# Second cross-attention: a new split of the softmax-denominator chunks between GpSimd and TensorE, and a new order for the GpSimd steps of each slot

A Trainium2 kernel in raw Bass, reviewed for correctness before it was run.

## The reference

~~~python
import numpy as np
import jax
import jax.numpy as jnp
def _softmax(x, axis=-1):
    return jax.nn.softmax(x, axis=axis)
def _gelu(x):
    return jax.nn.gelu(x, approximate=True)
def _silu(x):
    return jax.nn.silu(x)
def _sigmoid(x):
    return jax.nn.sigmoid(x)
def _layernorm(x, axis=-1, eps=1e-05):
    m = jnp.mean(x, axis=axis, keepdims=True)
    v = jnp.var(x, axis=axis, keepdims=True)
    return (x - m) / jnp.sqrt(v + eps)
def _scatter_add(tgt, idx, src, axis=0):
    return tgt.at[idx].add(src)
def _segment_sum(src, seg, n):
    return jax.ops.segment_sum(src, seg, n)
kernel_name = 'mk_flamingo_gated_d2_seqx_r4_22df6d'
def setup_inputs(seed: int=0):
    np.random.seed(seed)
    _w = jnp.asarray
    def _rec_inputs():
        import jax
        import jax.numpy as jnp
        _rk = jax.random.key(seed)
        x = -0.000125 + 0.9999 * jax.random.normal(jax.random.fold_in(_rk, 1), (4, 512, 512), jnp.float32)
        _lenS = 512 - jax.random.randint(jax.random.fold_in(_rk, 7), (4,), 0, max(1, 512 // 4) + 1, jnp.int32)
        _lenS2 = 1601 - jax.random.randint(jax.random.fold_in(_rk, 8), (4,), 0, max(1, 1601 // 4) + 1, jnp.int32)
        _ctx_2048P = jax.random.normal(jax.random.fold_in(_rk, 11), (4, 16, 512), jnp.float32)
        _ctx_2048c = jax.random.dirichlet(jax.random.fold_in(_rk, 511), 0.3 * jnp.ones((16,), jnp.float32), (4, 1601))
        _ctx_2048t = jnp.einsum('bsk,bkd->bsd', _ctx_2048c, _ctx_2048P)
        _ctx_2048t = _ctx_2048t * jax.lax.rsqrt(jnp.mean(jnp.square(_ctx_2048t)) + 1e-12) * 0.953939
        ctx_2048 = -0.000514642 + 1.00011 * (_ctx_2048t + 0.3 * jax.random.normal(jax.random.fold_in(_rk, 611), (4, 1601, 512), jnp.float32))
        _validS = jnp.arange(512)[None, :] < _lenS[:, None]
        _validS2 = jnp.arange(1601)[None, :] < _lenS2[:, None]
        _causal = jnp.tril(jnp.ones((512, 512), dtype=bool))
        mask_BxS2_bk0 = jnp.logical_not(jnp.broadcast_to(_validS2[:, :], (4, 1601)))
        _g = jax.random.normal(jax.random.fold_in(_rk, 9001), (2, 2), jnp.float32)
        _g = jnp.sign(_g) * jnp.maximum(jnp.abs(_g), 1.0) + (_g == 0) * 1.0
        g_xattn = _g[0]
        g_ffn = _g[1]
        return (x, ctx_2048, mask_BxS2_bk0, g_xattn, g_ffn)
    x, ctx_2048, mask_BxS2_bk0, g_xattn, g_ffn = _rec_inputs()
    def _L0_xattn_setup():
        import jax, jax.numpy as jnp
        import numpy as np
        key = jax.random.key(seed)
        k1, k2, k3 = jax.random.split(key, 3)
        B, S, D, M = (8, 512, 512, 128)
        hidden_states = jax.random.normal(k1, (B, S, D), dtype=jnp.float32)
        memory_tokens = jax.random.normal(k2, (B, M, D), dtype=jnp.float32)
        memory_mask = jax.random.randint(k3, (B, M), 0, 2).astype(jnp.bool_)
        return {'hidden_states': hidden_states, 'memory_tokens': memory_tokens, 'memory_mask': memory_mask}
    _L0_xattn_all = _L0_xattn_setup()
    _L0_xattn_in = {k: v for k, v in _L0_xattn_all.items() if k in ()}
    del _L0_xattn_all
    def _L0_ffn_setup():
        import jax, jax.numpy as jnp
        import numpy as np
        def fwht(x):
            n = x.shape[-1]
            orig_shape = x.shape
            x = x.reshape(-1, n)
            h = 1
            while h < n:
                x = x.reshape(-1, n // (2 * h), 2, h)
                a = x[:, :, 0, :]
                b = x[:, :, 1, :]
                x = jnp.stack([a + b, a - b], axis=2)
                h *= 2
            x = x.reshape(orig_shape)
            return x * (1.0 / jnp.sqrt(jnp.asarray(n, dtype=x.dtype)))
        def act_quant(x, bits):
            qb = 2.0 ** (bits - 1) - 1.0
            scale = qb / jnp.clip(jnp.max(jnp.abs(x), axis=-1, keepdims=True), 1e-05, None)
            q = jnp.clip(jnp.round(x * scale), -qb, qb) / scale
            return x + jax.lax.stop_gradient(q - x)
        def weight_quant(w):
            scale = jnp.clip(jnp.mean(jnp.abs(w)), 1e-05, None)
            q = jnp.clip(jnp.round(w / scale), -1.0, 1.0) * scale
            return w + jax.lax.stop_gradient(q - w)
        def hbitlinear(x, w, bits):
            xh = fwht(x)
            xq = act_quant(xh, bits)
            wq = weight_quant(w)
            return jnp.einsum('bsh,oh->bso', xq, wq)
        key = jax.random.key(seed)
        k1, k2, k3 = jax.random.split(key, 3)
        B, S, H = (4, 512, 512)
        I = 1024
        hidden_states = jax.random.normal(k1, (B, S, H), dtype=jnp.float32)
        w_up = jax.random.normal(k2, (I, H), dtype=jnp.float32) * 0.02
        w_down = jax.random.normal(k3, (H, I), dtype=jnp.float32) * 0.02
        return {'hidden_states': hidden_states, 'w_up': w_up, 'w_down': w_down}
    _L0_ffn_all = _L0_ffn_setup()
    _L0_ffn_in = {k: v for k, v in _L0_ffn_all.items() if k in ('w_up', 'w_down')}
    del _L0_ffn_all
    def _L1_xattn_setup():
        import math
        import jax, jax.numpy as jnp
        import numpy as np
        N_HEADS = 16
        key = jax.random.key(seed)
        k1, k2 = jax.random.split(key)
        qkv = jax.random.normal(k1, (2, 256, 512), dtype=jnp.float32)
        y = jax.random.normal(k2, (2, 256, 512), dtype=jnp.float32)
        return {'qkv': qkv, 'y': y}
    _L1_xattn_all = _L1_xattn_setup()
    _L1_xattn_in = {k: v for k, v in _L1_xattn_all.items() if k in ()}
    del _L1_xattn_all
    def _L1_ffn_setup():
        import jax, jax.numpy as jnp
        import numpy as np
        BLOCK_SIZE = 64
        SCALER_BLOCK_SIZE = 64
        NF4 = jnp.array([-1.0, -0.6962, -0.5251, -0.3949, -0.2844, -0.1848, -0.0911, 0.0, 0.0796, 0.1609, 0.2461, 0.3379, 0.4407, 0.5626, 0.723, 1.0], dtype=jnp.bfloat16)
        def nf4_quantize(w):
            flat = w.reshape(-1)
            n_blocks = flat.size // BLOCK_SIZE
            blocks = flat.reshape(n_blocks, BLOCK_SIZE)
            scalers_1 = jnp.max(jnp.abs(blocks), axis=1)
            scaler_mean = scalers_1.mean()
            centered = scalers_1 - scaler_mean
            nsb = n_blocks // SCALER_BLOCK_SIZE
            sb = centered.reshape(nsb, SCALER_BLOCK_SIZE)
            s_absmax = jnp.max(jnp.abs(sb), axis=1, keepdims=True)
            qf = 256.0 / (2.0 * s_absmax)
            q_scalers = jnp.clip(jnp.round(sb * qf), -128, 127).astype(jnp.int8).reshape(-1)
            scaled = (blocks / scalers_1[:, None]).reshape(-1)
            idx = jnp.argmin(jnp.abs(scaled[:, None] - NF4), axis=-1).astype(jnp.uint8)
            packed = idx[::2] << 4 | idx[1::2]
            return (q_scalers, qf[:, 0], scaler_mean, packed)
        def nf4_dequantize(q_scalers, qf, scaler_mean, packed, shape):
            first = NF4[(packed >> 4).astype(jnp.int32)]
            second = NF4[(packed & 15).astype(jnp.int32)]
            nsb = qf.shape[0]
            deq_scalers = (q_scalers.reshape(nsb, SCALER_BLOCK_SIZE) / qf[:, None]).reshape(-1).astype(jnp.bfloat16) + scaler_mean
            rep = jnp.repeat(deq_scalers, BLOCK_SIZE // 2)
            sf = first * rep
            ss = second * rep
            return jnp.stack([sf, ss], axis=-1).reshape(shape)
        def nf4_roundtrip(w):
            return nf4_dequantize(*nf4_quantize(w), w.shape)
        key = jax.random.key(seed)
        k0, k1, k2, k3 = jax.random.split(key, 4)
        d_model, d_ff = (512, 1408)
        x = jax.random.normal(k0, (4, 512, d_model), dtype=jnp.bfloat16)
        weight1 = jax.random.normal(k1, (d_ff, d_model), dtype=jnp.bfloat16) * 0.02
        weight2 = jax.random.normal(k2, (d_ff, d_model), dtype=jnp.bfloat16) * 0.02
        weight3 = jax.random.normal(k3, (d_model, d_ff), dtype=jnp.bfloat16) * 0.02
        return {'x': x, 'weight1': weight1, 'weight2': weight2, 'weight3': weight3}
    _L1_ffn_all = _L1_ffn_setup()
    _L1_ffn_in = {k: v for k, v in _L1_ffn_all.items() if k in ('weight1', 'weight2', 'weight3')}
    del _L1_ffn_all
    return {'x': x, 'ctx_2048': ctx_2048, 'mask_BxS2_bk0': mask_BxS2_bk0, 'g_xattn': g_xattn, 'g_ffn': g_ffn, 'L0_ffn_w_up': _L0_ffn_in['w_up'], 'L0_ffn_w_down': _L0_ffn_in['w_down'], 'L1_ffn_weight1': _L1_ffn_in['weight1'], 'L1_ffn_weight2': _L1_ffn_in['weight2'], 'L1_ffn_weight3': _L1_ffn_in['weight3']}
def reference(x, ctx_2048, mask_BxS2_bk0, g_xattn, g_ffn, L0_ffn_w_up, L0_ffn_w_down, L1_ffn_weight1, L1_ffn_weight2, L1_ffn_weight3):
    import jax
    import jax.numpy as jnp
    def _L0_xattn_ref(hidden_states, memory_tokens, memory_mask):
        import jax, jax.numpy as jnp
        import numpy as np
        B, S, D = hidden_states.shape
        scale = 1.0 / jnp.sqrt(jnp.asarray(D, hidden_states.dtype))
        scores = jnp.einsum('bsd,bmd->bsm', hidden_states, memory_tokens) * scale
        neg_inf = jnp.asarray(-1e+30, scores.dtype)
        scores = jnp.where(memory_mask[:, None, :], scores, neg_inf)
        attn = jax.nn.softmax(scores, axis=-1)
        readout = jnp.einsum('bsm,bmd->bsd', attn, memory_tokens)
        valid_b = jnp.any(memory_mask, axis=-1)
        out = jnp.where(valid_b[:, None, None], readout, jnp.zeros_like(readout))
        return out
    def _L0_ffn_ref(hidden_states, w_up, w_down):
        import jax, jax.numpy as jnp
        import numpy as np
        def fwht(x):
            n = x.shape[-1]
            orig_shape = x.shape
            x = x.reshape(-1, n)
            h = 1
            while h < n:
                x = x.reshape(-1, n // (2 * h), 2, h)
                a = x[:, :, 0, :]
                b = x[:, :, 1, :]
                x = jnp.stack([a + b, a - b], axis=2)
                h *= 2
            x = x.reshape(orig_shape)
            return x * (1.0 / jnp.sqrt(jnp.asarray(n, dtype=x.dtype)))
        def act_quant(x, bits):
            qb = 2.0 ** (bits - 1) - 1.0
            scale = qb / jnp.clip(jnp.max(jnp.abs(x), axis=-1, keepdims=True), 1e-05, None)
            q = jnp.clip(jnp.round(x * scale), -qb, qb) / scale
            return x + jax.lax.stop_gradient(q - x)
        def weight_quant(w):
            scale = jnp.clip(jnp.mean(jnp.abs(w)), 1e-05, None)
            q = jnp.clip(jnp.round(w / scale), -1.0, 1.0) * scale
            return w + jax.lax.stop_gradient(q - w)
        def hbitlinear(x, w, bits):
            xh = fwht(x)
            xq = act_quant(xh, bits)
            wq = weight_quant(w)
            return jnp.einsum('bsh,oh->bso', xq, wq)
        ACT_BITS = 8
        h = hbitlinear(hidden_states, w_up, ACT_BITS)
        h = jnp.square(jax.nn.relu(h))
        out = hbitlinear(h, w_down, ACT_BITS)
        return out
    def _L1_xattn_ref(qkv, y):
        import math
        import jax, jax.numpy as jnp
        import numpy as np
        N_HEADS = 16
        bs, width, length = qkv.shape
        ch = width // N_HEADS
        q = qkv.reshape(bs * N_HEADS, ch, length)
        k = v = y.reshape(bs * N_HEADS, ch, -1)
        scale = 1.0 / math.sqrt(math.sqrt(ch))
        weight = jnp.einsum('bct,bcs->bts', q * scale, k * scale)
        weight = jax.nn.softmax(weight.astype(jnp.float32), axis=-1).astype(weight.dtype)
        a = jnp.einsum('bts,bcs->bct', weight, v)
        return a.reshape(bs, -1, length)
    def _L1_ffn_ref(x, weight1, weight2, weight3):
        import jax, jax.numpy as jnp
        import numpy as np
        BLOCK_SIZE = 64
        SCALER_BLOCK_SIZE = 64
        NF4 = jnp.array([-1.0, -0.6962, -0.5251, -0.3949, -0.2844, -0.1848, -0.0911, 0.0, 0.0796, 0.1609, 0.2461, 0.3379, 0.4407, 0.5626, 0.723, 1.0], dtype=jnp.bfloat16)
        def nf4_quantize(w):
            flat = w.reshape(-1)
            n_blocks = flat.size // BLOCK_SIZE
            blocks = flat.reshape(n_blocks, BLOCK_SIZE)
            scalers_1 = jnp.max(jnp.abs(blocks), axis=1)
            scaler_mean = scalers_1.mean()
            centered = scalers_1 - scaler_mean
            nsb = n_blocks // SCALER_BLOCK_SIZE
            sb = centered.reshape(nsb, SCALER_BLOCK_SIZE)
            s_absmax = jnp.max(jnp.abs(sb), axis=1, keepdims=True)
            qf = 256.0 / (2.0 * s_absmax)
            q_scalers = jnp.clip(jnp.round(sb * qf), -128, 127).astype(jnp.int8).reshape(-1)
            scaled = (blocks / scalers_1[:, None]).reshape(-1)
            idx = jnp.argmin(jnp.abs(scaled[:, None] - NF4), axis=-1).astype(jnp.uint8)
            packed = idx[::2] << 4 | idx[1::2]
            return (q_scalers, qf[:, 0], scaler_mean, packed)
        def nf4_dequantize(q_scalers, qf, scaler_mean, packed, shape):
            first = NF4[(packed >> 4).astype(jnp.int32)]
            second = NF4[(packed & 15).astype(jnp.int32)]
            nsb = qf.shape[0]
            deq_scalers = (q_scalers.reshape(nsb, SCALER_BLOCK_SIZE) / qf[:, None]).reshape(-1).astype(jnp.bfloat16) + scaler_mean
            rep = jnp.repeat(deq_scalers, BLOCK_SIZE // 2)
            sf = first * rep
            ss = second * rep
            return jnp.stack([sf, ss], axis=-1).reshape(shape)
        def nf4_roundtrip(w):
            return nf4_dequantize(*nf4_quantize(w), w.shape)
        w1 = nf4_roundtrip(weight1)
        w2 = nf4_roundtrip(weight2)
        w3 = nf4_roundtrip(weight3)
        a = jnp.einsum('bsd,fd->bsf', x, w1)
        b = jnp.einsum('bsd,fd->bsf', x, w2)
        h = jax.nn.silu(a) * b
        return jnp.einsum('bsf,df->bsd', h, w3)
    x = x + jnp.tanh(g_xattn[0]) * _L0_xattn_ref(_layernorm(x, axis=-1), ctx_2048, mask_BxS2_bk0)
    x = x + jnp.tanh(g_ffn[0]) * _L0_ffn_ref(_layernorm(x, axis=-1), L0_ffn_w_up, L0_ffn_w_down)
    x = x + jnp.tanh(g_xattn[1]) * _L1_xattn_ref(_layernorm(x, axis=-1), ctx_2048)
    x = x + jnp.tanh(g_ffn[1]) * _L1_ffn_ref(_layernorm(x, axis=-1), L1_ffn_weight1, L1_ffn_weight2, L1_ffn_weight3)
    return x
_drawn_inputs = setup_inputs
def setup_inputs(seed=0):
    import zlib
    import numpy as np
    out = dict(_drawn_inputs(seed))
    spreads = {'g_ffn': (-1.0, 0.2)}
    factors = {}
    for name, (base, spread) in spreads.items():
        noise = np.random.default_rng([zlib.crc32(name.encode()), seed]).standard_normal(out[name].shape)
        drawn = base * np.exp(spread * noise) if base else spread * noise
        out[name] = jnp.asarray(drawn.astype(out[name].dtype))
    for name, factor in factors.items():
        out[name] = (out[name] * factor).astype(out[name].dtype)
    return out
~~~

## The kernel before

This version passed the check below.

Parts that the change does not touch are left out, as marked.

~~~python
from contextlib import ExitStack
import numpy as np
import concourse.bass as bass
from concourse import mybir
F32 = mybir.dt.float32
BF16 = mybir.dt.bfloat16
F16 = mybir.dt.float16
F32R = mybir.dt.float32r
U8 = mybir.dt.uint8
ALU = mybir.AluOpType
ACT = mybir.ActivationFunctionType
AX = mybir.AxisListType
P = 128
B, S, D = 4, 512, 512
M = 1601
ST = S // P
DC = D // P
MC = (M + P - 1) // P
ML = M - (MC - 1) * P
EPS = 1e-5
KEY_RANGE = 2.0 ** 13
KEY_SCALE = float(D // 16) ** -0.5
# ... lines 23 to 48 left out
MOMENTS = 6
def cross_attention_0(nc, shared, x_dram, ctx_dram, ctxT_dram, mask_dram, raw_dram, weights_dram, bit_raw_dram, bit_dram):
    X, ident, gates = shared["X"], shared["ident"], shared["gates"]
    with ExitStack() as stack:
        def sb(name, shape, dt=F32):
            return stack.enter_context(nc.sbuf_tensor(name, shape, dt))
        def ps(name, shape):
            return stack.enter_context(nc.psum_tensor(name, shape, F32))
        def sem(name):
            return stack.enter_context(nc.semaphore(name))
        PIECE = (M + 3) // 4
        MP = 4 * PIECE
        SCALE = float(D) ** -0.5
        K = B * ST
        GROUPS = [(0, 4), (4, 8), (8, MC - 1), (MC - 1, MC)]
        C = sb("a_ctx", [P, MC, D])
        CT = sb("a_ctxT", [P, DC, MP])
        BLOCK, SBLOCK = 64, 64
        W = raw_dram[0].shape[0] * raw_dram[0].shape[1] // P
        NB = W // BLOCK
        BLOCKS = NB * P
        QP = BLOCKS // (2 * SBLOCK)
        N = 6
        WP, BP = 3 * W // N, 3 * NB // N
        BITES = 8
        BITES_AT = {3: 4, 4: 3, 5: 4, 6: 3, 7: 4, 8: 4, 9: 4, 10: 3, 11: 4, 12: 4, 13: 4, 14: 4, 15: 3}
        TOPS_AT = {0: [0, 1], 1: [2], 3: [3]}
        for b in range(1, B):
            TOPS_AT.update({4 * b: [4 * b, 4 * b + 1], 4 * b + 1: [4 * b + 2, 4 * b + 3]})
        MAGIC = 1.5 * 2.0 ** 23
# ... lines 79 to 100 left out
        BIT_PIECES = 4
        BIT_COLS = bit_raw_dram[0].shape[0] * bit_raw_dram[0].shape[1] // (P * BIT_PIECES)
        BITS_SUMMED_FROM, BITS_FROM = 1, 8
# ... lines 104 to 110 left out
        flat_in = nc.dram_tensor("a_scalers", [3, BLOCKS], BF16).ap()
        flat_out = nc.dram_tensor("a_scalers_back", [3, BLOCKS], BF16).ap()
        flat_tops = nc.dram_tensor("a_weight_tops", [P, 4], F32).ap()
        flat_ctx_top = nc.dram_tensor("a_ctx_top", [P], F32).ap()
        flat_sums = nc.dram_tensor("a_scaler_sums", [P, 3], F32).ap()
# ... lines 116 to 142 left out
        TP = [ps(f"a_tp{j}", [P, 512]) for j in range(2)]
        O = [ps(f"a_o{j}", [P, 512]) for j in range(2)]
# ... lines 145 to 195 left out
        LN_STEPS = ST + MOMENTS
# ... lines 197 to 274 left out
        def _(pool):
# ... lines 276 to 279 left out
            def clip_bits(m):
# ... lines 281 to 285 left out
                nc.gpsimd.tensor_scalar(bit_out[j][:], bit[j][:], 1.0, None, ALU.min).then_inc(bit_done, 1)
            def normalize(b):
                pool.wait_ge(var_ready, b + 1)
                if b > 0:
# ... lines 290 to 299 left out
            def weigh(n):
                pool.wait_ge(levels_ready, n + 1)
                nc.gpsimd.tensor_tensor(blocks(wr[:, n, :]), blocks(picked[:]), spread(deq[:, n, :]), ALU.mult).then_inc(weight_ready, 1)
            normalize(0)
            normalize(1)
            pool.wait_ge(deq_loaded, 48)
            scale(0)
            for n in range(N):
                if n + 1 < N:
                    scale(n + 1)
                if n in (1, 3):
                    normalize(2 + n // 2)
                weigh(n)
                if n > 1:
# ... lines 314 to 316 left out
        def _(dve):
# ... lines 318 to 440 left out
            for k in range(K):
# ... lines 442 to 462 left out
                for _ in range(BITES_AT.get(k, 0)):
                    bite(*bites.pop(0))
            assert not bites
            add_out(K - 2)
            context_scales()
# ... lines 468 to 635 left out
def ffn_0(nc, shared, bit_dram, had_dram, keys_dram, key_parts_dram):
    X, ident, ident_bf, gates = shared["X"], shared["ident"], shared["ident_bf"], shared["gates"]
    with ExitStack() as stack:
        def sb(name, shape, dt=F32):
            return stack.enter_context(nc.sbuf_tensor(name, shape, dt))
        def ps(name, shape):
            return stack.enter_context(nc.psum_tensor(name, shape, F32))
        def sem(name):
            return stack.enter_context(nc.semaphore(name))
        wuT_dram, wdT_dram = bit_dram
        I = wuT_dram.shape[1]
        IC = I // P
        LEVELS = 1
        SPAN = IC >> LEVELS
        QB = 127.0
        MAGIC = 1.5 * 2.0 ** 23
        SHRINK = 2.0 ** -9
        GROWN = 2.0 ** 18 * float(I) ** -0.5
        LAG = 2
# ... lines 655 to 676 left out
        G, MK = keys_dram.shape[0], keys_dram.shape[2]
        KEYS_FROM, KEY_STEPS = 0, 4
        RESTS_FROM = KEYS_FROM + 2
# ... lines 680 to 683 left out
        Q = 2 * B * ST
# ... lines 685 to 690 left out
        Y = [ps(f"b_y{j}", [P, I]) for j in range(2)]
        T = [ps(f"b_t{j}", [P, I]) for j in range(2)]
# ... lines 693 to 719 left out
        LN_STEPS = ST + MOMENTS
# ... lines 721 to 747 left out
        def _(pool):
# ... lines 749 to 751 left out
            pool.wait_ge(consts_ready, 2)
            def normalize(b):
                pool.wait_ge(var_ready, b + 1)
                if b > 0:
# ... lines 756 to 765 left out
            def transform(k):
# ... lines 767 to 771 left out
                last.then_inc(g_ready, 1)
            normalize(0)
            for b in range(B):
                if b + 1 < B:
                    normalize(b + 1)
                for t in range(ST):
                    transform(b * ST + t)
        @block.vector
        def _(dve):
# ... lines 781 to 843 left out
            for i in range(len(units) + LAG):
                u = units[i] if i < len(units) else None
                v = units[i - LAG] if i >= LAG else None
                if u is not None and u[0] in (0, 2):
                    rest(u)
                alone = v is not None and v[0] == 2 and v[1] == B - 1
                if pending is not None and not alone:
                    quantize(pending)
                    pending = None
                if v is not None and v[0] in (0, 2):
                    scale(v)
                    if pending is not None:
                        quantize(pending)
                    pending = v
                if v is not None and v[0] == 3:
                    add(v)
                if v == (0, 0, ST - 1):
# ... lines 861 to 863 left out
                    layernorm(1)
                if u is not None and u[0] == 1 and u[1] > 0 and u[1] + 1 < B and u[2] == 0:
                    layernorm(u[1] + 1)
                g, step = divmod(i - RESTS_FROM, KEY_STEPS)
# ... lines 868 to 922 left out
                    if u[0] in (0, 2):
                        move(u)
                    elif u[0] == 1:
                        rise(u)
                    if u[0] == 1 and u[2] == 1 and u[1] + 1 < B:
                        normalized(u[1] + 1)
                g, step = divmod(i - KEYS_FROM, KEY_STEPS)
                if 0 <= g < G and step in (0, 2):
                    split_keys(g, step // 2)
                if step == 1 and 1 <= g <= G - 1:
                    store_keys(g - 1)
                    if g + 1 < G:
                        load_keys(g + 1)
            store_keys(G - 1)
            for j in range(2):
                act.wait_ge(k_stored[j], 32 * G // 2)
        @block.tensor
        def _(pe):
            pe.wait_ge(shared["ident_ready"], 1)
            def transposes(u):
                i, (stage, b, t) = quantized[u], u
                if i >= 2:
                    pe.wait_ge(rest_ready, i - 1)
                if stage == 0:
                    pe.wait_ge(xn_ready, tile(u) + 1)
                    src, n = xn[:, t, :], DC
                else:
                    pe.wait_ge(g_ready, tile(u) + 1)
                    src, n = gg[tile(u) % 2][:], IC
                for c in range(n):
                    last = nc.tensor.transpose(T[i % 2][:, c * P:(c + 1) * P], src[:, c * P:(c + 1) * P], ident[:])
                last.then_inc(t_full, 1)
            def products(u):
                i, (stage, b, t) = at[u], u
                if i >= 2:
                    before = units[i - 2]
                    if before[0] in (0, 2):
                        pe.wait_ge(moved, quantized[before] + 1)
                    elif before[0] == 1:
                        pe.wait_ge(relu_done, tile(before) + 1)
                    else:
                        pe.wait_ge(x_added, tile(before) + 1)
                y = Y[i % 2]
                if stage == 0:
                    pe.wait_ge(rest_ready, quantized[u] + 1)
                    pe.wait_ge(had_loaded, 16)
                    for c in range(DC):
                        for part in range(2):
                            last = nc.tensor.matmul(y[:, 0:D], xp[part][:, t, c, :], had[:, c, :], start=c == 0 and part == 0, stop=c == DC - 1 and part == 1)
                elif stage == 1:
                    pe.wait_ge(wu_loaded, 16)
                    pe.wait_ge(turned[1, t], 16 * (b + 1))
                    for half in range(2):
                        cols = slice(half * D, (half + 1) * D)
                        for c in range(DC):
                            last = nc.tensor.matmul(y[:, cols], xqT[:, t, c, :], wuT[:, c, cols], start=c == 0, stop=c == DC - 1)
                elif stage == 2:
                    pe.wait_ge(rest_ready, quantized[u] + 1)
                    for s in range(IC // SPAN):
                        cols = slice(s * SPAN * P, (s + 1) * SPAN * P)
                        for c in range(SPAN):
                            for part in range(2):
                                last = nc.tensor.matmul(y[:, cols], gp[part][:, t, s * SPAN + c, :], had[:, c, 0:SPAN * P],
                                                        start=c == 0 and part == 0, stop=c == SPAN - 1 and part == 1)
                else:
                    pe.wait_ge(wd_loaded, 16)
                    pe.wait_ge(turned[3, t], 16 * (b + 1))
                    for c in range(IC):
                        last = nc.tensor.matmul(y[:, 0:D], hqT[:, t, c, :], wdT[:, c, :], start=c == 0, stop=c == IC - 1)
                last.then_inc(y_full, 1)
            for i in range(len(units) + LAG):
                if i < len(units) and units[i][0] in (0, 2):
                    transposes(units[i])
                if i >= LAG:
                    products(units[i - LAG])
def cross_attention_1(nc, shared, key_parts_dram, values_dram, weights_dram):
    X, ident, gates = shared["X"], shared["ident"], shared["gates"]
    score_scale = shared["ctx_scales"][:, 1:2]
    with ExitStack() as stack:
        def sb(name, shape, dt=F32):
            return stack.enter_context(nc.sbuf_tensor(name, shape, dt))
        def ps(name, shape):
            return stack.enter_context(nc.psum_tensor(name, shape, F32))
        def sem(name):
            return stack.enter_context(nc.semaphore(name))
        H, CH = 4, 32
        G = B * ST
        TB = D // P
        MK = key_parts_dram[0].shape[2]
        PIECE = 402
        STARTS = [0, 400, 800, MK - PIECE]
        KM = 3 * CH
        KA = KM + 1
        ONES = 2.0 ** 9
        RING = 4
        POOLED = [0, 1, 2, 3, 5, 7, 8, 10]
        NP = len(POOLED)
        EXPS, CHUNKS = H * MC, MC
        SUMMED = [c for c in range(MC) if c not in POOLED]
        TURN = 4
        PAIRS = H * TB * 2
        UNITS = PAIRS + 1
        AHEAD, ROWS_AT = PAIRS // 2, 8
        khigh = [sb(f"c_khigh{j}", [P, MK], F16) for j in range(2)]
        xn = sb("c_xn", [P, D])
        qhigh = [sb(f"c_qhigh{j}", [P, D], F16) for j in range(2)]
        qrest = sb("c_qrest", [P, D], F16)
        QZ = [sb(f"c_qdiag{j}", [P, H, D], F16) for j in range(2)]
        K = [sb(f"c_keys{j}", [KA, H, MK], F16) for j in range(2)]
        Q = [sb(f"c_queries{j}", [KA, H, D], F16) for j in range(2)]
        VT = [sb(f"c_VT{j}", [P, MC, P]) for j in range(2)]
        prob = [sb(f"c_prob{j}", [P, H, D]) for j in range(RING)]
        psum4 = sb("c_prob_sum", [P, H, D])
        ones32 = sb("c_ones", [P, CH])
        stats = sb("c_stats", [P, 1, 6])
        mv = sb("c_mean_var", [P, 2])
        nmean = sb("c_nmean", [P, 1])
        ve = sb("c_ve", [P, 1])
        eps = sb("c_eps", [P, 1])
        rstd = sb("c_rstd", [P, 1])
        nshift = sb("c_nshift", [P, 1])
        nhalf = sb("c_nhalf", [P, 1])
        piece_max = [sb(f"c_piece_max{j}", [P, H * TB, 2]) for j in range(2)]
        nmax = sb("c_nmax", [P, TB, H])
        nrow = sb("c_nrow", [H, D], F16)
        rden = sb("c_rden", [P, D])
        taken = sb("c_out_taken", [P, D])
        U = [ps(f"c_unit{j}", [P, 2, 512]) for j in range(2)]
        STp = [ps(f"c_scores{h}", [P, D]) for h in range(2)]
        O = ps("c_out", [P, D])
        DEN = ps("c_den", [P, D])
        k_loaded = [sem(f"c_k_loaded{j}") for j in range(2)]
        v_loaded = [sem(f"c_v_loaded{j}") for j in range(2)]
        consts_ready = sem("c_consts_ready")
        var_ready = sem("c_var_ready")
        rstd_ready = sem("c_rstd_ready")
        xn_ready = sem("c_xn_ready")
        qhigh_ready = sem("c_qhigh_ready")
        qrest_ready = sem("c_qrest_ready")
        stacked = sem("c_stacked")
        diag_loaded = sem("c_diag_loaded")
        unit_full = sem("c_unit_full")
        unit_read = sem("c_unit_read")
        nmax_ready = sem("c_nmax_ready")
        nrow_ready = sem("c_nrow_ready")
        nrow_loaded = sem("c_nrow_loaded")
        scores_ready = sem("c_scores_ready")
        exp_done = sem("c_exp_done")
        pv_done = sem("c_pv_done")
        out_done = sem("c_out_done")
        den_done = sem("c_den_done")
        sums_taken = sem("c_sums_taken")
        rden_ready = sem("c_rden_ready")
        out_taken = sem("c_out_taken")
        gain_ready = sem("c_gain_ready")
        x_added = sem("c_x_added")
        stat_steps = sem("c_stat_steps")
        PARTS = 4
        STACKS, ROWS, DIAGS = 16 * (H * 3 + 3), 16 * H, 16 * H
        EXPS0, PV0, UNITS0, FULL0, SCORES0 = 2, RING, 2, 1, 1
        def wait(eng, signal, value):
            if not isinstance(value, int) or value > 0:
                eng.wait_ge(signal, value)
        def every_slot(eng, slot):
            slot(-1, TURN - 1, False, True, True, True)
            for j in range(TURN):
                slot(j, j, True, True, True, True)
            with eng.Fori(1, G // TURN - 1) as i:
                for j in range(TURN):
                    slot(i * TURN + j, j, True, True, True, True)
            for j in range(TURN):
                g = G - TURN + j
                slot(g, j, True, g < G - 1, g < G - 2, g < G - 3)
        def turn(n, j):
            return n * 8 + 16 - 8 * j
        def place(n, k):
            if isinstance(n, int) and n < 2:
                return n * UNITS + k
            return n * UNITS + k - 1 + (k >= ROWS_AT)
        def rows_place(n):
            if isinstance(n, int) and n in (0, G - 1):
                return place(n, PAIRS - 1) + 1
            return n * UNITS + UNITS + ROWS_AT - 1
        def unit_stream(g, j, main, nxt, more):
            n = g + 1
            if not nxt:
                return []
            first = range(AHEAD, PAIRS) if not isinstance(n, int) or n > 1 else range(PAIRS)
            stream = [("pair", n, j + 1, k) for k in first]
            if more and main:
                stream += [("pair", g + 2, j + 2, k) for k in range(ROWS_AT)]
# ... lines 1114 to 1117 left out
        def bank(unit):
            what, n, j, k = unit
            if not isinstance(n, int):
                n = j + 2 * TURN
            return (rows_place(n) if what == "rows" else place(n, k)) % 2
        block = stack.enter_context(nc.Block())
        @block.sync
        def _(sp):
            def load_keys(n, j):
                if not isinstance(n, int) or n > 1:
                    sp.wait_ge(unit_full, FULL0 + place(n - 2, PAIRS - 1) + 1)
                sp.dma_start(khigh[j][:], key_parts_dram[0][bass.ds(n, 1), :, :].rearrange("o p s -> p (o s)")).then_inc(k_loaded[j], 16)
            def load_values(n, j):
                src = values_dram[bass.ds(n, 1), :, :]
                sp.dma_start(VT[j][:, 0:MC - 1, :], src[:, 0:(MC - 1) * P, :].rearrange("o (c p) k -> p (o c) k", p=P)).then_inc(v_loaded[j], 16)
                sp.dma_start(VT[j][0:ML, MC - 1, :], src[:, (MC - 1) * P:M, :].rearrange("o p k -> p (o k)")).then_inc(v_loaded[j], 16)
            def load_diagonal(n, j):
                sp.wait_ge(qhigh_ready, n + 1)
                if not isinstance(n, int) or n > 1:
                    sp.wait_ge(unit_full, FULL0 + place(n - 2, PAIRS - 1) + 1)
                for h in range(H):
                    head = slice(h * CH, (h + 1) * CH)
                    sp.dma_start(QZ[j][head, h, :], qhigh[j][head, :]).then_inc(diag_loaded, 16)
            load_keys(0, 0)
            load_keys(1, 1)
            sp.wait_ge(consts_ready, 3)
            load_diagonal(0, 0)
            sp.wait_ge(consts_ready, 4)
            def slot(g, j, main, nxt, more, later):
                n, o = g + 1, (j + 1) % 2
                if nxt:
                    sp.wait_ge(qrest_ready, n + 1)
                    if main:
                        sp.wait_ge(scores_ready, SCORES0 + g * EXPS)
                    for part, (k, q) in enumerate(((0, qhigh[o]), (1, qhigh[o]), (0, qrest))):
                        rows = slice(part * CH, (part + 1) * CH)
                        for h in range(H):
                            sp.dma_start(Q[o][rows, h, :], q[h * CH:(h + 1) * CH, :]).then_inc(stacked, 16)
                        src = key_parts_dram[k][bass.ds(n, 1), :, :].rearrange("o (h c) m -> c (o h) m", h=H)
                        sp.dma_start(K[o][rows, :, :], src).then_inc(stacked, 16)
                    if main:
                        sp.wait_ge(pv_done, PV0 + g * CHUNKS)
                    load_values(n, o)
                    sp.wait_ge(stacked, (n + 1) * STACKS)
                if more:
                    if main:
                        load_keys(g + 2, j % 2)
                    load_diagonal(g + 2, j % 2)
                if nxt:
                    sp.wait_ge(nrow_ready, n + 1)
                    for h in range(H):
                        sp.dma_start(Q[o][KM:KA, h, :], nrow[h:h + 1, :]).then_inc(nrow_loaded, 16)
            every_slot(sp, slot)
            for k in range(3):
                sp.dma_start_transpose(shared["turned_weights"][k][:], weights_dram[k]).then_inc(shared["turned_loaded"][k], 16)
        @block.gpsimd
        def _(pool):
            steps = Steps(pool, consts_ready)
            steps.link(pool.memset(nhalf[:], -0.5))
            steps.link(pool.memset(eps[:], EPS))
            def normalize(n):
                pool.wait_ge(var_ready, n + 1)
                wait(pool, xn_ready, n)
                nc.gpsimd.tensor_tensor(ve[:], mv[:, 1:2], eps[:], ALU.add).then_inc(rstd_ready, 1)
                pool.wait_ge(rstd_ready, 3 * n + 1)
                nc.gpsimd.tensor_tensor(rstd[:], ve[:], nhalf[:], ALU.pow).then_inc(rstd_ready, 1)
                pool.wait_ge(rstd_ready, 3 * n + 2)
                nc.gpsimd.tensor_tensor(nshift[:], nmean[:], rstd[:], ALU.mult).then_inc(rstd_ready, 1)
            def rest_of_q(n, j):
                pool.wait_ge(qhigh_ready, n + 1)
                wait(pool, stacked, n * STACKS)
                nc.gpsimd.tensor_tensor(qrest[:], xn[:], qhigh[j][:], ALU.subtract).then_inc(qrest_ready, 1)
            def add_gain(g):
                pool.wait_ge(out_taken, g + 1)
                pool.wait_ge(rden_ready, PARTS * (g + 1))
                nc.gpsimd.tensor_tensor(taken[:], taken[:], rden[:], ALU.mult).then_inc(gain_ready, 1)
                pool.wait_ge(gain_ready, g + 1)
                x = X[:, bass.ds(g, 1), :].rearrange("p o d -> p (o d)")
                nc.gpsimd.tensor_tensor(x, x, taken[:], ALU.add).then_inc(x_added, 1)
            def add_up(g, j, i):
                c = POOLED[i]
                if i == 1:
                    wait(pool, den_done, g)
                else:
                    pool.wait_ge(sums_taken, g * NP + i)
                pool.wait_ge(exp_done, EXPS0 + g * EXPS + H * (c + 1))
                a = prob[(j * MC + POOLED[0]) % RING] if i == 1 else psum4
                nc.gpsimd.tensor_tensor(psum4[:], a[:], prob[(j * MC + c) % RING][:], ALU.add).then_inc(sums_taken, 2 if i == 1 else 1)
            normalize(0)
            steps.link(pool.memset(QZ[0][:], 0.0))
            rest_of_q(0, 0)
            steps.link(pool.memset(QZ[1][:], 0.0))
            normalize(1)
            rest_of_q(1, 1)
            steps.link(pool.memset(ones32[:], 1.0))
            for j in range(2):
                steps.link(pool.memset(K[j][KM:KA, :, :], ONES))
            normalize(2)
            def slot(g, j, main, nxt, more, later):
                if not main:
                    return
                add_up(g, j, 1)
                add_up(g, j, 2)
                add_up(g, j, 3)
                add_up(g, j, 4)
                add_up(g, j, 5)
                if not isinstance(g, int) or g > 0:
                    add_gain(g - 1)
                add_up(g, j, 6)
                if later:
                    normalize(g + 3)
                add_up(g, j, 7)
                if more:
                    rest_of_q(g + 2, j % 2)
            every_slot(pool, slot)
            add_gain(G - 1)
            pool.wait_ge(x_added, G)
        @block.vector
        def _(dve):
            dve.sem_inc(unit_read, UNITS0)
            def moments_begun(n):
                x = X[:, bass.ds(n, 1), :].rearrange("p o d -> p (o d)")
                wait(dve, rstd_ready, 3 * n)
                nc.vector.bn_stats(stats[:, 0, :], x).then_inc(stat_steps, 1)
            def moments_joined(n):
                nc.vector.bn_aggr(mv[:], stats[:, 0, :]).then_inc(stat_steps, 1)
            def moments_done(n):
                dve.wait_ge(stat_steps, 2 * n + 2)
                nc.vector.tensor_scalar(nmean[:], mv[:, 0:1], -1.0, None, ALU.mult).then_inc(var_ready, 1)
            def statistics(n):
                moments_begun(n)
                dve.wait_ge(stat_steps, 2 * n + 1)
                moments_joined(n)
                moments_done(n)
            def maximum(unit):
                what, n, j, k = unit
                dve.wait_ge(unit_full, FULL0 + place(n, k) + 1)
                nc.vector.tensor_reduce(piece_max[j % 2][:, k // 2, k % 2:k % 2 + 1], U[bank(unit)][:, :, 0:PIECE], axis=AX.XY, op=ALU.max).then_inc(unit_read, 1)
                if k == PAIRS - 1:
                    dve.wait_ge(unit_read, UNITS0 + place(n, k) + 1)
                    nc.vector.tensor_reduce(nmax[:].rearrange("p t h -> p h t"), piece_max[j % 2][:].rearrange("p (h t) a -> p h t a", h=H), axis=AX.X,
                                            op=ALU.max, negate=True).then_inc(nmax_ready, 1)
            def keep_rows(unit):
                n = unit[1]
                wait(dve, nrow_loaded, n * ROWS)
                dve.wait_ge(unit_full, FULL0 + rows_place(n) + 1)
                nc.vector.tensor_scalar(nrow[:], U[bank(unit)][0:H, 0, :], 1.0 / ONES, None, ALU.mult).then_inc(unit_read, 1)
                dve.wait_ge(unit_read, UNITS0 + rows_place(n) + 1)
                dve.sem_inc(nrow_ready, 1)
            def finish(g, i):
                cols = slice(i * D // PARTS, (i + 1) * D // PARTS)
                if i == 0:
                    dve.wait_ge(den_done, g + 1)
                    wait(dve, gain_ready, g)
                nc.vector.reciprocal(rden[:, cols], DEN[:, cols]).then_inc(rden_ready, 1)
            statistics(0)
            statistics(1)
            def slot(g, j, main, nxt, more, later):
                before = main and (not isinstance(g, int) or g > 0)
                stream = unit_stream(g, j, main, nxt, more)
                if before and not stream:
                    for i in range(PARTS):
                        finish(g - 1, i)
                for u, unit in enumerate(stream):
                    if before and u in range(3, 3 + 2 * PARTS, 2):
                        finish(g - 1, (u - 3) // 2)
                    if later and unit[2:] == (j + 2, 0):
                        moments_begun(g + 3)
                        dve.wait_ge(stat_steps, 2 * (g + 3) + 1)
                    if unit[0] == "rows":
                        keep_rows(unit)
                    else:
                        maximum(unit)
                    if later and unit[2:] == (j + 2, 0):
                        moments_joined(g + 3)
                    if later and unit[2:] == (j + 2, 2):
                        moments_done(g + 3)
                if not main:
                    statistics(2)
            every_slot(dve, slot)
            for i in range(PARTS):
                finish(G - 1, i)
            dve.wait_ge(rden_ready, PARTS * G)
        @block.scalar
        def _(act):
            act.sem_inc(exp_done, EXPS0)
            def split_queries(n, j):
                act.wait_ge(rstd_ready, 3 * n + 3)
                x = X[:, bass.ds(n, 1), :].rearrange("p o d -> p (o d)")
                wait(act, qrest_ready, n)
                nc.scalar.activation(xn[:], x, ACT.Identity, bias=nshift[:], scale=rstd[:]).then_inc(xn_ready, 1)
                act.wait_ge(xn_ready, n + 1)
                if not isinstance(n, int) or n > 1:
                    act.wait_ge(stacked, (n - 1) * STACKS)
                    act.wait_ge(diag_loaded, (n - 1) * DIAGS)
                nc.scalar.copy(qhigh[j][:], xn[:]).then_inc(qhigh_ready, 1)
            def take_out(g):
                act.wait_ge(out_done, g + 1)
                wait(act, x_added, g)
                nc.scalar.activation(taken[:], O[:], ACT.Copy, scale=gates[:, 1:2]).then_inc(out_taken, 1)
            def exponentials(g, j, c):
                w = P if c < MC - 1 else ML
                for h in range(H):
                    if c == 1 and h == 0 and (not isinstance(g, int) or g > 0):
                        take_out(g - 1)
                    act.wait_ge(scores_ready, SCORES0 + g * EXPS + H * c + h + 1)
                    if h == 0:
                        act.wait_ge(pv_done, PV0 + g * CHUNKS + c - RING + 1)
                        if c >= RING and c - RING in POOLED:
                            act.wait_ge(sums_taken, g * NP + POOLED.index(c - RING) + 1)
                        elif c < RING and c - RING + MC in POOLED:
                            wait(act, sums_taken, (g - 1) * NP + POOLED.index(c - RING + MC) + 1)
                    nc.scalar.activation(prob[(j * MC + c) % RING][0:w, h, :], STp[h % 2][0:w, :], ACT.Exp, scale=score_scale[0:w]).then_inc(exp_done, 1)
            split_queries(0, 0)
            def slot(g, j, main, nxt, more, later):
                if not main:
                    split_queries(1, 1)
                    exponentials(0, 0, 0)
# ... lines 1336 to 1345 left out
        def _(pe):
# ... lines 1347 to 1375 left out
            def out(g, j, c):
# ... lines 1377 to 1384 left out
                if c == MC - 1:
                    last.then_inc(out_done, 1)
                elif c not in SUMMED:
                    last.then_inc(pv_done, 1)
            def den(g, j, c):
# ... lines 1390 to 1396 left out
            def den_of_sum(g):
                pe.wait_ge(sums_taken, (g + 1) * NP)
                for h in range(H):
                    last = nc.tensor.matmul(DEN[h * CH:(h + 1) * CH, :], ones32[:], psum4[:, h, :], start=False, stop=True)
# ... lines 1401 to 1411 left out
            def slot(g, j, main, nxt, more, later):
                stream = unit_stream(g, j, main, nxt, more)
                if not main:
                    for unit in stream:
                        rows(unit) if unit[0] == "rows" else pair(unit)
# ... lines 1417 to 1419 left out
                    return
                before = not isinstance(g, int) or g > 0
                gaps = placed(before)
                free_gaps = H * MC - len(gaps)
# ... lines 1424 to 1445 left out
                ROWS_GAP = 4 + round((AHEAD + ROWS_AT) * H * MC / UNITS)
                for c in range(1, MC + 1):
                    for h in range(H):
# ... lines 1449 to 1452 left out
                        products(4 * c + h)
                if not nxt:
                    den(g, j, MC - 1)
                    den_of_sum(g)
                assert given == len(stream), (given, len(stream))
            every_slot(pe, slot)
def ffn_1(nc, shared, weights_dram, out_dram):
    X, ident, ident_bf, gates = shared["X"], shared["ident"], shared["ident_bf"], shared["gates"]
    with ExitStack() as stack:
        def sb(name, shape, dt=F32):
            return stack.enter_context(nc.sbuf_tensor(name, shape, dt))
        def ps(name, shape):
            return stack.enter_context(nc.psum_tensor(name, shape, F32))
        def sem(name):
            return stack.enter_context(nc.semaphore(name))
        F = weights_dram[0].shape[0]
        FC = F // P
# ... lines 1470 to 1481 left out
        HALF_RANGE = 2.0 ** 14
# ... lines 1483 to 1485 left out
        U = [ps(f"d_u{j}", [P, 2, 512]) for j in range(2)]
        O = [ps(f"d_o{t}", [P, 512]) for t in range(ST)]
# ... lines 1488 to 1502 left out
        UNITS = ST + FC
        LN_STEPS, H_STEPS = ST + MOMENTS, 1
# ... lines 1505 to 1635 left out
def program(nc, x, ctx, mask, g_xattn, g_ffn, w_up, w_down, w1, w2, w3, had, ctxT, keys, values, out, stages="ABCD"):
    with ExitStack() as stack:
        X = stack.enter_context(nc.sbuf_tensor("x_resident", [P, B * ST, D], F32))
        ident = stack.enter_context(nc.sbuf_tensor("ident", [P, P], F32))
        ident_bf = stack.enter_context(nc.sbuf_tensor("ident_bf", [P, P], BF16))
        weight_stats = stack.enter_context(nc.sbuf_tensor("weight_stats", [P, 4], F32))
        weight_tops, bit_scales = weight_stats[:, 0:2], weight_stats[:, 2:4]
        ctx_scales = stack.enter_context(nc.sbuf_tensor("ctx_scales", [P, 4], F32))
        gates = stack.enter_context(nc.sbuf_tensor("gates", [P, 4], F32))
        graw = stack.enter_context(nc.sbuf_tensor("gates_raw", [P, 4], F32))
        def sem(name):
            return stack.enter_context(nc.semaphore(name))
# ... lines 1648 to 1651 left out
        weights = [nc.dram_tensor(f"weights_back{k}", list(w.shape), BF16).ap() for k, w in enumerate((w1, w2, w3))]
        bit_weights = [nc.dram_tensor(f"bit_weights{k}", list(w.shape), BF16).ap() for k, w in enumerate((w_up, w_down))]
# ... lines 1654 to 1675 left out
        if "B" in stages:
            key_parts = [nc.dram_tensor(f"key_parts{k}", list(keys.shape), F16).ap() for k in range(2)]
            ffn_0(nc, shared, bit_weights, had, keys, key_parts)
        if "C" in stages:
            turned = [[P, DC, w.shape[0]] for w in weights[:2]] + [[P, weights[2].shape[1] // P, D]]
            shared["turned_weights"] = [stack.enter_context(nc.sbuf_tensor(f"turned_weights{k}", t, BF16)) for k, t in enumerate(turned)]
# ... lines 1682 to 1690 left out
_INS = ["x", "ctx_2048", "mask_BxS2_bk0", "g_xattn", "g_ffn", "L0_ffn_w_up", "L0_ffn_w_down",
        "L1_ffn_weight1", "L1_ffn_weight2", "L1_ffn_weight3"]
def kernel(**inputs):
# ... lines 1694 to 1705 left out
    for name, a in laid_out.items():
        arrays[f"in_{name}"] = a
        args.append(nc.dram_tensor(f"in_{name}", a.shape, mybir.dt.from_np(a.dtype), kind="ExternalInput").ap())
    args.append(nc.dram_tensor("out_x", (B, S, D), F32, kind="ExternalOutput").ap())
# ... lines 1710 to 1713 left out
~~~

## The change

The softmax denominators of the second cross-attention are built partly by GpSimd, which adds probability chunks into `psum4`, and partly by ones-matmuls on TensorE. The change moves one more chunk to GpSimd, nine of thirteen instead of eight, and spaces the chunks left to TensorE evenly at 4, 7, 10 and 12. The unrolled `add_up` calls become a loop over `NP`. The layernorm step for group g+3 is issued after the third addition and the residual update for group g-1 after the fifth, so that both are spread through the slot.

~~~diff
--- before.py
+++ after.py
@@ -1014,9 +1014,9 @@
         KM = 3 * CH
         KA = KM + 1
         ONES = 2.0 ** 9
         RING = 4
-        POOLED = [0, 1, 2, 3, 5, 7, 8, 10]
+        POOLED = [0, 1, 2, 3, 5, 6, 8, 9, 11]
         NP = len(POOLED)
         EXPS, CHUNKS = H * MC, MC
         SUMMED = [c for c in range(MC) if c not in POOLED]
         TURN = 4
@@ -1215,19 +1215,14 @@
             normalize(2)
             def slot(g, j, main, nxt, more, later):
                 if not main:
                     return
-                add_up(g, j, 1)
-                add_up(g, j, 2)
-                add_up(g, j, 3)
-                add_up(g, j, 4)
-                add_up(g, j, 5)
-                if not isinstance(g, int) or g > 0:
-                    add_gain(g - 1)
-                add_up(g, j, 6)
-                if later:
-                    normalize(g + 3)
-                add_up(g, j, 7)
+                for i in range(1, NP):
+                    add_up(g, j, i)
+                    if i == 3 and later:
+                        normalize(g + 3)
+                    if i == 5 and (not isinstance(g, int) or g > 0):
+                        add_gain(g - 1)
                 if more:
                     rest_of_q(g + 2, j % 2)
             every_slot(pool, slot)
             add_gain(G - 1)
~~~

## The check

The check is the build for the chip, then a run in the instruction-level simulator with its race detector on. The run must end, and the outputs must be finite and agree with the reference within bounds. The ways it can end:

A. it passes
B. a data race: two accesses to the same memory (SBUF, PSUM or DRAM) that nothing orders, a PSUM bank conflict among them
C. a semaphore race: a wait that different increments can meet, or an increment or clear that is not ordered with a wait and can change what the wait sees
D. deadlock or hang: instructions wait on each other for ever, whether the build finds the cycle, the simulator stops, or the run times out
E. NaN or inf turns up in an output or on the way
F. wrong values: finite, but they differ from the reference by more than the check allows
G. a read of memory that was never written or still holds another tile's data, or an access out of bounds
H. the build refuses the kernel: no space, an operand or instruction that the hardware rules do not allow, or a check of the builder such as low-precision accumulation
I. the chip stops the program with an error

## The review, before the run

`MC` is 13, `H` 4, `RING` 4, `PAIRS` 32, `AHEAD` 16 and `ROWS_AT` 8. `NP` becomes 9 and `SUMMED` becomes [4, 7, 10, 12].

**Counts on `sums_taken`.** `add_up` adds 2 for i = 1 and 1 for i = 2..8, so 9 = `NP` per group. The wait `g * NP + i` matches. ACT's waits use `POOLED.index`. The wrap cases are chunk 9 (index 7, awaited at c = 0) and chunk 11 (index 8, awaited at c = 2). Safe.

**`prob` ring.** Every reuse waits for `pv_done`, and for `sums_taken` when the old chunk was pooled. Chunk 0 is read with chunk 1, covered by the double increment. Each summed chunk still has a pooled chunk after it, except 12, as before. Safe as far as shown.

**`psum4` and `DEN`.** `add_up` with i = 1 waits `den_done` ≥ g. `den_of_sum` waits `(g + 1) * NP`. The first summed chunk is still 4, so the accumulation should open as before. Chunk 12, the only short one, stays off GpSimd, so no unwritten rows are added.

**`add_gain(g - 1)` after i = 5.** It needs `take_out` at c = 1 and `finish` at stream units 3 to 9. ACT can reach c = 11 before it needs `add_up` 6. Safe.

**`normalize(g + 3)` after i = 3.** This deserves the least trust. It used to follow `add_up` 6 and now stands before `add_up` 4. Its first line, `pool.wait_ge(var_ready, n + 1)`, needs `moments_done(g + 3)`. DVE issues that only after the maximum of unit (g+2, k = 2), so TensorE must already have produced that unit.

While GpSimd waits, `sums_taken` stops at g·9 + 4. ACT at c = 9 needs chunk 5, index 4, so g·9 + 5, and stops before exp (9, 0). With two `STp` banks TensorE can issue scores (9, 0) and (9, 1), but (9, 2) needs exp (9, 0). TensorE's loop starts at c = 1, so it stalls at gap 4·8 + 2 = 34. The awaited unit must therefore come within gaps 0 to 33.

- Steady slots have 33 units: 16 of n = g+1, 8 of g+2, the rows unit, then 8 more. The awaited unit has index 18. With 52 gaps less 18 for `out` and the denominators, it falls near gap 28. It passes narrowly.
- Slot g = 0 differs. `first` is `range(PAIRS)` for n = 1, so 32 pairs come first. `place` confirms this: `place(1, k)` = 33 + k and `place(2, 0)` = 65. The awaited unit (2, 2) has index 34 of 49. With 52 gaps less 16 for `out` and the denominators, the rate is about 1.4 units per free gap. The 35th unit falls near gap 36, beyond the stall at 34.

The resulting cycle in slot 0:
- GpSimd in `normalize(3)` waits for `var_ready` ≥ 4.
- DVE waits for `unit_full` of (2, 2).
- TensorE waits at score (9, 2) for exp (9, 0).
- ACT waits for `sums_taken` ≥ 5.
- Only `add_up(0, 0, 4)` supplies that, and it stands behind `normalize(3)` in GpSimd's queue.

The old order put `normalize` after `add_up` 6, with only chunk 10 behind it. That chunk blocks nothing before c = 1 of the next slot.

The unit placement lines of TensorE are left out. `ROWS_GAP = 4 + round((AHEAD + ROWS_AT) * H * MC / UNITS)` points to a proportional spread. A front-loaded one could escape.

**Other parts of `normalize`.** `xn_ready` ≥ g+3 needs `split_queries(g + 2)`, which must come early in the slot because the diagonal load depends on it. Overwriting `ve`, `rstd` and `nshift` stays guarded by that wait. Layouts, dtypes and space are unchanged, and the sums only regroup in fp32.

Chances: A 0.17, B 0.04, C 0.01, D 0.73, E 0.01, F 0.02, G 0.01, H 0.01, I 0.00.
Forecast: D

## The result

The version deadlocked.

~~~text
DeadlockException: Deadlock detected!
simulate(): machine quiescent with 20 timeline(s) still parked — deadlock:
  core 0 I-10100: parked on DeviceAcquire { device: Engine { engine: PE, component: WAIT_STAGE }, role: OTHER, parts: DeviceParts { mask: 65535, mode: 0 } }
  core 0 I-10100: parked on SemWait { wait: SyncWait { sync_type: semaphore, id: 223, ant_name: Some("c_exp_done"), wait_mode: sem_ge_imm, wait_value: Some(39), wait_reg: None }, receive_overhead_ns: 29 }
  core 0 I-10102: parked on DeviceAcquire { device: Engine { engine: PE, component: WAIT_STAGE }, role: OTHER, parts: DeviceParts { mask: 65535, mode: 0 } }
  core 0 I-10103: parked on DeviceAcquire { device: Engine { engine: PE, component: WAIT_STAGE }, role: OTHER, parts: DeviceParts { mask: 65535, mode: 0 } }
  core 0 I-10105: parked on DeviceAcquire { device: Engine { engine: PE, component: WAIT_STAGE }, role: OTHER, parts: DeviceParts { mask: 65535, mode: 0 } }
  core 0 I-10108: parked on DeviceAcquire { device: Engine { engine: PE, component: WAIT_STAGE }, role: OTHER, parts: DeviceParts { mask: 65535, mode: 0 } }
  core 0 I-4884: parked on SemWait { wait: SyncWait { sync_type: semaphore, id: 220, ant_name: Some("c_nrow_ready"), wait_mode: sem_ge_imm, wait_value: Some(2), wait_reg: None }, receive_overhead_ns: 0 }
  core 0 I-5402: parked on SemWait { wait: SyncWait { sync_type: semaphore, id: 210, ant_name: Some("c_var_ready"), wait_mode: sem_ge_imm, wait_value: Some(4), wait_reg: None }, receive_overhead_ns: 8 }
  core 0 I-6212: parked on SemWait { wait: SyncWait { sync_type: semaphore, id: 217, ant_name: Some("c_unit_full"), wait_mode: sem_ge_imm, wait_value: Some(66), wait_reg: None }, receive_overhead_ns: 7 }
  core 0 I-6214: parked on DeviceAcquire { device: Engine { engine: DVE, component: WAIT_STAGE }, role: OTHER, parts: DeviceParts { mask: 65535, mode: 0 } }
  core 0 I-6216: parked on DeviceAcquire { device: Engine { engine: DVE, component: WAIT_STAGE }, role: OTHER, parts: DeviceParts { mask: 65535, mode: 0 } }
  core 0 I-6218: parked on DeviceAcquire { device: Engine { engine: DVE, component: WAIT_STAGE }, role: OTHER, parts: DeviceParts { mask: 65535, mode: 0 } }
  core 0 I-7540: parked on SemWait { wait: SyncWait { sync_type: semaphore, id: 227, ant_name: Some("c_sums_taken"), wait_mode: sem_ge_imm, wait_value: Some(5), wait_reg: None }, receive_overhead_ns: 8 }
  core 0 I-7542: parked on DeviceAcquire { device: Engine { engine: Activation, component: WAIT_STAGE }, role: OTHER, parts: DeviceParts { mask: 65535, mode: 0 } }
[cut]
~~~

## The repair

A later version passed the same check. Against the failing version:

~~~diff
--- before.py
+++ after.py
@@ -1212,19 +1212,19 @@
             steps.link(pool.memset(ones32[:], 1.0))
             for j in range(2):
                 steps.link(pool.memset(K[j][KM:KA, :, :], ONES))
             normalize(2)
             def slot(g, j, main, nxt, more, later):
                 if not main:
                     return
                 for i in range(1, NP):
                     add_up(g, j, i)
-                    if i == 3 and later:
+                    if i == 6 and later:
                         normalize(g + 3)
                     if i == 5 and (not isinstance(g, int) or g > 0):
                         add_gain(g - 1)
                 if more:
                     rest_of_q(g + 2, j % 2)
             every_slot(pool, slot)
             add_gain(G - 1)
             pool.wait_ge(x_added, G)
         @block.vector
~~~

## Why

`normalize(g + 3)` stands too early in GpSimd's queue, at `if i == 3 and later:`. Its first line is `pool.wait_ge(var_ready, n + 1)`, and it now comes before `add_up(g, j, 4)`. In slot 0 the signal it waits for is itself downstream of that addition.

The printed values place the stall in slot g = 0.

- **GpSimd** waits for `c_var_ready` 4, which is `normalize(3)`. Before it, `add_up` 1 to 3 have given 2 + 1 + 1, so `sums_taken` is 4. `add_up(0, 0, 4)`, which adds chunk 5, stands behind it.
- **ACT** waits for `c_sums_taken` 5. That is `exponentials` at c = 9, h = 0: c - `RING` is chunk 5, `POOLED.index(5)` is 4, and 4 + 1 = 5. The fifth count comes only from `add_up(0, 0, 4)`.
- **TensorE** waits for `c_exp_done` 39. With `EXPS0` = 2 that is 37 exponentials, so it needs number 36 counted from zero, which is (9, 0). That is the exponential ACT has not issued.
- **DVE** waits for `c_unit_full` 66. With `FULL0` = 1 the place is 64, and `place(1, 31)` = 33 + 31. This is the last pair of group 1.

In slot 0 `first` is `range(PAIRS)`, so DVE's stream is 32 pairs of n = 1, then 8 of n = 2. `moments_done(3)`, which raises `var_ready` from 3 to 4, follows the maximum of (2, 2). That is three units beyond where DVE stands.

So GpSimd waits for DVE, DVE for TensorE's next unit, TensorE for ACT, and ACT for an addition queued behind GpSimd's wait. SP's wait for `c_nrow_ready` 2 is a bystander. It needs the rows unit of group 1, which has place 73, later still.

The repair's one line, `if i == 6 and later:`, puts `normalize` after `add_up` 6 again, as in the passing version. By then `sums_taken` in slot 0 is 7. ACT needs 5 at c = 9, 6 at c = 10 and 7 at c = 12. At c = 11 the old chunk is 7, which is not pooled.

ACT can therefore run through chunk 12 while GpSimd waits. The next count it lacks is chunk 9's, at c = 0 of the next group. In TensorE's `products(4 * c + h)` numbering the stall point moves from about 38 to about 54 of 4 to 55, past the awaited units. The edge from `normalize` back to chunk 5 is gone, so this is a cure and does not merely silence the check.

The new `POOLED` list is not the cause. The repair keeps it and passes, and chunk 5 has index 4 in both lists. The loop form and the place of `add_gain` stay too; `add_gain` still follows `add_up` 5, as before the change.

Two things stay unsettled. The lines that place units among scores are left out, so 39 could belong to score (9, 2) or to a product reading (9, 0); both need the same exponential. Nor does the run show whether later slots, where only 16 pairs come before group g+2, would have stalled, because slot 0 stopped first.

## On a chip

It would hang there too: the cycle is made of the kernel's own semaphore waits on in-order engine streams, and the Trainium skill's page "Debugging Trainium Hangs" names an unsatisfiable set of semaphore waits as a cause of kernel hangs. No run on a chip is shown.

## The review in hindsight

The review was right, in the letter and in the cycle. The deciding step was to ask what `normalize(g + 3)` waits for and which later addition ACT needs meanwhile, then to treat slot 0 apart: "`first` is `range(PAIRS)` for n = 1, so 32 pairs come first." The printed waits 4, 5 and 39 match its `var_ready`, `sums_taken` and exp (9, 0).

One statement about the cycle was off: "DVE waits for `unit_full` of (2, 2)." The run shows 66, which is unit (1, 31). The review's own figures came near this: with its 35th unit near gap 36 and the stall at gap 34, DVE stops a little short of (2, 2); the run shows three units short. The cycle is the same. Apart from the cycle, "except 12, as before" was loose: before the change chunk 11 had no pooled chunk after it either.

Its "It passes narrowly" for steady slots is neither confirmed nor refuted by the run.

## What to carry to other kernels

When a wait is moved earlier in one engine's queue, list what now stands behind it and ask whether its signal depends, through the other engines, on any of that. Find how far each engine can run with the counts already given, and compare that with where the awaited signal is made. Work the first trip separately, since its stream can be longer than the steady one. Here the awaited unit was number 35 in slot 0, and DVE stopped at number 32.
